# A change to a kernel

A Trainium2 kernel in raw Bass. Each change is traced through the code before it is run; then its result is given, and at the end why.

## The inputs

From the reference program:

~~~python
kernel_name = 'mk_metaformer_d1_conv_nhwc1024_r4_d81d26'
~~~

The reference program's inputs, by name, type and shape:

~~~text
x: float32 [1, 64, 32, 256]
L0_conv_pairs: float32 [1, 32, 32, 32]
L0_conv_ln_m_g: float32 [64]
L0_conv_ln_m_b: float32 [64]
L0_conv_ln_p_g: float32 [32]
L0_conv_ln_p_b: float32 [32]
L0_conv_Wq: float32 [64, 64]
L0_conv_Wk: float32 [64, 64]
L0_conv_Wv: float32 [64, 64]
L0_conv_Wg: float32 [64, 64]
L0_conv_bg: float32 [64]
L0_conv_Wb: float32 [32, 8]
L0_conv_Wo: float32 [64, 64]
L0_conv_bo: float32 [64]
L0_ffn_router_w: float32 [256, 8]
L0_ffn_router_b: float32 [8]
L0_ffn_gate_w: float32 [8, 256, 512]
L0_ffn_gate_b: float32 [8, 512]
L0_ffn_up_w: float32 [8, 256, 512]
L0_ffn_up_b: float32 [8, 512]
L0_ffn_down_w: float32 [8, 512, 256]
L0_ffn_down_b: float32 [8, 256]
~~~

## The kernel

This version passes the check below. Parts that the changes do not touch are left out, as marked.

~~~python
import concourse.bass as bass
from concourse import mybir
from contextlib import ExitStack
D_MODEL = 64
N_SEQ = 32
L_COL = 256
HEADS = 8
D_HEAD = D_MODEL // HEADS
P_DIM = 32
EXPERTS = 8
FF = 512
P = 128
N_HALF = N_SEQ // 2
QUADS = N_HALF // 4
L_HALF = L_COL // 2
GROUP = 4
CHUNK = 16
PAIR = 2 * CHUNK
PAIRS = L_COL // PAIR
TOK = CHUNK * N_SEQ
VCOL = D_HEAD + 1
Q_SCALE = float(D_HEAD) ** -0.5
TOKENS = D_MODEL * N_SEQ
TILES = TOKENS // P
TOP_K = 2
SLOTS = P
BLOCKS = (TOKENS * TOP_K + EXPERTS * (SLOTS - 1)) // SLOTS
BODY = (BLOCKS - 3) // 4
W_EXP = 2 * 2 * FF + (FF // P) * L_COL
W_PIECE = W_EXP // 3
ASSIGN = TILES * TOP_K
PIECES = 4
PIECE = ASSIGN // PIECES
EPS_COL = 1e-6
EPS_TOK = 1e-5
def build(nc, x, pairs, ln_m_g, ln_m_b, ln_p_g, ln_p_b, Wq, Wk, Wv, Wg, bg, Wb, Wo, bo,
# ... lines 37 to 40 left out
    with ctx:
        def sb(name, shape, dt=fp32):
# ... lines 43 to 57 left out
        att_t = sb("att_t", [P, TOK])
# ... lines 59 to 66 left out
        bias_t = sb("bias_t", [64, 2 * P], fp16)
        pick = sb("pick", [64, P], fp16)
        head_mask = sb("head_mask", [P, GROUP])
        kb_head = sb("kb_head", [P, GROUP])
# ... lines 71 to 78 left out
        before = k_lo[:, 384:512]
        banks = ctx.enter_context(nc.psum_tensor("bank", [P, 8, 512], fp32))
        bank = [banks[:, i, :] for i in range(8)]
        order = (0, 2, 1, 3)
# ... lines 83 to 117 left out
        g_col, b_col, bo_col, bg_col, qb_col, kb_col, vb_col, gb_col = (small[:, 144 + i:145 + i] for i in range(8))
# ... lines 119 to 124 left out
        rw_sb = small[:, 192:208].rearrange("p (c e) -> p c e", c=2)
        rb_row = small[:, 208:216]
        spare_row = small[:, 216:217]
# ... lines 128 to 136 left out
        ws_flat = w_stage[:].rearrange("p k w -> p (k w)")
        def two(flat, at, size, dt=None, parts=None):
# ... lines 139 to 161 left out
        iota_f = att_t[:, 128:256]
        r_thr = att_t[:, 256:272].bitcast(i32)
        thr_f = att_t[:, 272:288]
        r_tid = att_t[:, 288:304].bitcast(i32)
        tid_f = att_t[:, 304:320]
        r_rev = att_t[:, 320:328].bitcast(i32)
        rev_f = att_t[:, 328:336]
        an_flat = att_n[:].rearrange("p u c v -> p (u c v)")
        at_flat = att
        r_logit = an_flat[:, 0:128].rearrange("p (n e) -> p n e", n=TILES)
        r_top = an_flat[:, 128:384].rearrange("p (k n e) -> p k n e", k=TOP_K, n=TILES)
        r_mark = an_flat[:, 384:512].rearrange("p (n e) -> p n e", n=TILES)
# ... lines 174 to 182 left out
        r_cum, r_base = g_pre[:, 480:488], g_pre[:, 488:496]
# ... lines 184 to 186 left out
        r_ints = q_hi.bitcast(i32)
        r_wh, r_wl = q_lo[:, 0:ASSIGN], q_lo[:, ASSIGN:2 * ASSIGN]
        r_ecmp = g_pre[:, 0:BLOCKS * EXPERTS].rearrange("p (b e) -> p b e", b=BLOCKS)
        r_tab = k_lo.bitcast(fp32)
        ga_flat = gate[:].rearrange("p a b -> p (a b)")
        t_gather, t_scatter, t_expert = (ga_flat[:, 64 * i:64 * i + BLOCKS].bitcast(i32) for i in range(3))
# ... lines 193 to 196 left out
            def step(ins):
                ins.then_inc(signal, 1)
                count[0] += 1
                eng.wait_ge(signal, count[0])
                return count[0]
            return step
        names = """
            const_p const_v z_in0 z_in1 dve_step x_in0 x_in1 x_in2 x_in3 par_in pairs_in pair_par_in r_in
# ... lines 205 to 211 stand in the diff
            rw_ready rt_ps rt_sb logit_ps lt_ready lt_ps rs_ready xn_act xn_pool rows_out x1_out
            route_p sel_ready route_ps shift_ready prob_ready den_ready wfirst_ready w_ready
            block_ready values_pool place_ready tab_ps tables_ready bias_rows up_rows zero_ready pad_out
# ... lines 215 to 221 left out
        def _(sp):
# ... lines 223 to 226 left out
            for h in range(2):
                rows = slice(64 * h, 64 * h + 64)
                for k, w in enumerate((Wq, Wk, Wv, Wg)):
                    sp.dma_start(w_raw[rows, 64 * k:64 * k + 64], w).then_inc(s["par_in"], 16)
                for col, v in ((g_col, ln_m_g), (b_col, ln_m_b), (bo_col, bo), (bg_col, bg)):
                    sp.dma_start(col[rows, :], v.rearrange("(d a) -> d a", a=1)).then_inc(s["par_in"], 16)
                sp.dma_start(wo_half[rows, :], Wo).then_inc(s["par_in"], 16)
            sp.dma_start(rw_sb, router_w.rearrange("(c p) e -> p c e", p=P)).then_inc(s["r_in"], 16)
            sp.dma_start(rb_row, router_b.partition_broadcast(P)).then_inc(s["r_in"], 16)
            def load_weights(e):
                parts = (gate_w[e].rearrange("(c p) i -> p c i", p=P), up_w[e].rearrange("(c p) i -> p c i", p=P),
                         down_w[e].rearrange("(c p) l -> p c l", p=P))
                for k in range(3):
                    if e >= 1:
                        if k < 2:
                            sp.wait_ge(s["w_hi_done"], 2 * (e - 1) + k + 1)
                        sp.wait_ge(s["w_lo_done"], 3 * (e - 1) + k + 1)
                    c = 2 if k < 2 else 4
                    sp.dma_start(w_stage[:, k, :].rearrange("p (c i) -> p c i", c=c),
# ... lines 246 to 252 stand in the diff
                    .then_inc(s[f"z_in{j % 2}"], 16)
            load_weights(0)
            sp.wait_ge(s["zst_act"], QUADS - 1)
            sp.wait_ge(s["zst_dve"], 1)
# ... lines 257 to 263 left out
            for part in range(2):
                sp.wait_ge(s["x1_ready"], 1 + PAIRS // 2 * (part + 1))
                cols = slice(L_HALF * part, L_HALF * (part + 1))
                for h in range(2):
                    sp.dma_start(o_view[h, :, :, cols], x_rows[64 * h:64 * h + 64, :, cols])\
                        .then_inc(s["x1_out"], 16)
            sp.wait_ge(s["zero_ready"], 1)
            sp.dma_start(out[TOKENS:TOKENS + SLOTS, :], ws_flat[:, 0:L_COL]).then_inc(s["pad_out"], 16)
            sp.dma_start(down_b_all, down_b.rearrange("e l -> (e l)").partition_broadcast(P)).then_inc(s["bias_rows"], 16)
            r_view = token_rows.rearrange("(d h n) l -> h d n l", h=2, n=N_HALF)
            for part in range(2):
                if part == 0:
                    sp.wait_ge(s["xn_act"], TILES // 2)
                else:
                    sp.wait_ge(s["xn_act"], TILES - 4)
                    sp.wait_ge(s["xn_pool"], 4)
# ... lines 280 to 283 left out
            sp.wait_ge(s["x1_out"], 64)
            sp.wait_ge(s["rt_ps"], 2 * (TILES // 4))
            sp.dma_start(gate_b_all, gate_b.rearrange("e i -> (e i)").partition_broadcast(P)).then_inc(s["bias_rows"], 16)
            sp.wait_ge(s["rows_out"], 64)
            up_rows = up_b.rearrange("e i -> (e i)")
            for part in range(2):
                if part == 1:
                    sp.wait_ge(s["x_got0"], 16)
                half = slice(EXPERTS * FF // 2 * part, EXPERTS * FF // 2 * (part + 1))
                sp.dma_start(up_b_all[:, half], up_rows[half].partition_broadcast(P)).then_inc(s["up_rows"], 16)
            def turn_hidden(b):
                if b >= 2:
                    sp.wait_ge(s["y_ps"], b - 1)
                sp.wait_ge(s["hh_ready"], b + 1)
                sp.dma_start_transpose(t_hi[b % 2], h_hi[b % 2]).then_inc(s[f"th_in{b % 2}"], 16)
                sp.wait_ge(s["hl_ready"], b + 1)
                sp.dma_start_transpose(t_lo[b % 2], h_lo[b % 2]).then_inc(s[f"tl_in{b % 2}"], 16)
            for b in range(BLOCKS - 1):
                turn_hidden(b)
            sp.wait_ge(s["x1_out"], 64)
            sp.wait_ge(s["pad_out"], 16)
            for i in range(2):
                sp.wait_ge(s[f"y_landed{i}"], 16 * ((BLOCKS + 1 - i) // 2))
        @block.gpsimd
        def _(pool):
            const = steps(pool, s["const_p"])
# ... lines 310 to 315 left out
            for h in range(2):
                rows = pick[32 * h:32 * h + 32, :].rearrange("p (u n) -> p u n", u=4)
# ... lines 318 to 335 left out
            pool.wait_ge(s["pair_v"], 1)
# ... lines 337 to 340 left out
            def split_weights():
                prep(pool.tensor_tensor(w_lo[0:64, :], w_fold[0:64, :], w_hi[0:64, :], ALU.subtract))
                for b in range(2):
                    rows = slice(64 * b, 64 * b + 64)
# ... lines 345 to 348 left out
            for k in range(0, 2 * QUADS, 2):
                pool.wait_ge(s["zhi_ready"], k + 1)
                pool.tensor_tensor(z_parts[k][:, :, 1, :], z_tok[k].rearrange("p (t d) -> p t d", t=8),
                                   z_parts[k][:, :, 0, :], ALU.subtract).then_inc(s["zlo_pool"], 1)
            def gate_plus_one(j):
                pool.wait_ge(s["gate_ready"], j + 1)
                pool.tensor_scalar(gate[:, j % 2, :], gate[:, j % 2, :], 1.0, None, ALU.add).then_inc(s["gate_one"], 1)
            def weights_low(e, pieces):
                for k in pieces:
# ... lines 358 to 360 left out
                    pool.tensor_tensor(lo, w_stage[:, k, :], hi, ALU.subtract).then_inc(s["w_lo_done"], 1)
            def weights_split(e):
# ... lines 363 to 369 left out
                pool.tensor_tensor(lo, w_stage[:, k, :], hi, ALU.subtract).then_inc(s["w_lo_done"], 1)
# ... lines 371 to 402 left out
            for n in range(TILES - 4, TILES):
                pool.tensor_scalar(xn[:, n, :], x_rows[:, n, :], mv[:, n, 0:1], rs_col[:, n:n + 1],
                                   ALU.subtract, ALU.mult).then_inc(s["xn_pool"], 1)
            pool.wait_ge(s["prob_ready"], 1)
            pool.tensor_scalar(r_den, r_exp, 1.0, None, ALU.add).then_inc(s["den_ready"], 1)
# ... lines 408 to 413 left out
            for piece in range(PIECES):
                if piece == PIECES // 2:
                    pool.tensor_tensor(r_values[:, TILES:, 0:BLOCKS], r_block[:, TILES:, :],
                                       tid_f.unsqueeze(2).broadcast_to([P, TILES, BLOCKS]), ALU.mult)                        .then_inc(s["values_pool"], 1)
                cols = slice(PIECE * piece, PIECE * (piece + 1))
                for part, w in ((1, r_wh), (2, r_wl)):
                    pool.tensor_tensor(r_values[:, cols, BLOCKS * part:BLOCKS * (part + 1)], r_block[:, cols, :],
                                       w[:, cols].unsqueeze(2).broadcast_to([P, PIECE, BLOCKS]), ALU.mult)\
                        .then_inc(s["values_pool"], 1)
            pool.wait_ge(s["tables_ready"], 1)
            pool.wait_ge(s["rows_out"], 64)
            pool.wait_ge(s["x1_out"], 64)
            pool.wait_ge(s["pad_out"], 16)
            def gather(b):
                if b >= 2:
                    pool.wait_ge(s["xt_ps"], b - 1)
                pool.indirect_dma_start(xg[b % 2], None, token_rows,
                                        bass.IndirectOffsetOnAxis(t_gather[:, b:b + 1], 0))\
                    .then_inc(s[f"x_got{b % 2}"], 16)
            def scatter(b):
# ... lines 434 to 440 left out
                pool.indirect_dma_start(out, bass.IndirectOffsetOnAxis(t_scatter[:, b:b + 1], 0), yw[b % 2], None,
                                        compute_op=ALU.add).then_inc(s[f"y_landed{b % 2}"], 16)
# ... lines 443 to 451 left out
        def _(pe):
            def keep_warm(count, free_bank=bank[7]):
                for _ in range(count):
                    pe.matmul(free_bank[:], ident_h[:], ones_h[:].unsqueeze(1).broadcast_to([P, 4, P]),
                              start=True, stop=True)
            def fold_vectors():
# ... lines 458 to 463 left out
                for c in range(2):
                    mm = pe.matmul(bank[7][:, 8:16], minus_mean, rw_sb[:, c, :], start=(c == 0), stop=(c == 1))
# ... lines 466 to 472 stand in the diff
                    mm = pe.matmul(out_v[:, :, i % 8], pr[1][rows, i % 8, :], wb_sb[rows, :], start=True, stop=True)
                mm.then_inc(s["pe_bias"], 1)
            def centre(k):
                h, q = stages[k]
                if k < QUADS:
                    pe.wait_ge(s["xcol_act"] if q == 1 else s["xcol_dve"], {0: 4, 2: 8, 1: 4, 3: 10}[q])
# ... lines 479 to 485 stand in the diff
                    mm = pe.matmul(bank[k][:, P * i:P * i + P], x_col[q][i][:, L_HALF * h:L_HALF * h + L_HALF],
                                   center, start=True, stop=True)
                mm.then_inc(s["cen_ready"], 1)
            def stack_tokens(k):
# ... lines 490 to 497 stand in the diff
                                      ident_h[:])
# ... lines 499 to 510 stand in the diff
                if first:
                    pe.wait_ge(s["w_prep"], N_PREP)
                    pe.wait_ge(s["zst_act"], QUADS - 1)
                    pe.wait_ge(s["zst_dve"], 1)
# ... lines 515 to 531 left out
            def gates(j, z):
                pe.wait_ge(s["k_ready"], GROUP * (j + 1))
                for w, st in ((w_hi, True), (w_lo, False)):
                    for c in range(2):
                        mm = pe.matmul(bank[5][64 * c:64 * c + 64, :], w[:, 192:256],
                                       z[:, TOK * c:TOK * c + TOK]
                                       .rearrange("p (q u n) -> p u q n", q=4, u=4), start=st, stop=not st)
# ... lines 539 to 545 stand in the diff
                        pe.matmul(bank[2 * c + g], pick[:],
                                  bias_t[:, P * g:P * g + P].unsqueeze(1).broadcast_to([64, 4, P]),
                                  start=True, stop=False, skip_group_check=True)
                for q in range(4):
                    for u in range(4):
                        i = 4 * q + u
                        for c in range(2):
                            for g in range(2):
                                r0 = 64 * c + 32 * g
                                mm = pe.matmul(bank[2 * c + g][32 * u:32 * u + 32, P * q:P * q + P],
                                               q_sb[par][r0:r0 + 32, 32 * i:32 * i + 32],
                                               k_exp[r0:r0 + 32, :, 32 * i:32 * i + 32],
                                               start=False, stop=True, skip_group_check=True)
                mm.then_inc(s["s_ps"], 1)
# ... lines 560 to 587 left out
            def pe_step(j, par, first=False):
# ... lines 589 to 598 left out
                scores(j + 1, 1 - par)
                gates(j + 1, z)
# ... lines 601 to 612 stand in the diff
                pe_step(2 * i + 2, 0)
            def router_tokens(c, k):
# ... lines 615 to 674 left out
            expert_reg = [pe.alloc_register(f"pe_expert{i}") for i in range(4)]
            def load_expert(b, at):
                pe.reg_load(expert_reg[at], t_expert[0:1, bass.ds(b, 1)])
            def weights_of(at):
                return pe.snap(expert_reg[at], min_val=0, max_val=EXPERTS - 1) * (2 * W_EXP)
            def tokens_in(turn, par, first=False):
                b = 2 * turn + par
                pe.wait_ge(s[f"x_got{par}"], 16 * (turn + 1))
# ... lines 683 to 700 left out
            def down(turn, par, e, first=False, last=False):
# ... lines 702 to 704 left out
                else:
                    pe.wait_ge(s[f"th_in{par}"], 16 * (turn + 1))
# ... lines 707 to 709 left out
                for hs, w in ((t_hi, 0), (t_hi, 1), (t_lo, 0)):
                    if hs is t_lo:
                        if last:
                            pe.wait_ge(s["hl_ready"], b + 1)
                        else:
                            pe.wait_ge(s[f"tl_in{par}"], 16 * (turn + 1))
                    for c in range(4):
                        mm = pe.matmul(YB[:, 0:L_COL], hs[par][:, c, :],
                                       w_exp[:, w * W_EXP + 2 * W_PIECE + c * L_COL:][:, bass.ds(e, L_COL)],
                                       start=(n == 0), stop=(n == 11))
                        n += 1
                mm.then_inc(s["y_ps"], 1)
# ... lines 722 to 732 stand in the diff
            for b in range(3):
                load_expert(b, b)
# ... lines 735 to 761 left out
        def _(act):
            for i in range(4):
                rows = slice(32 * i, 32 * i + 32)
                act.dma_start(pr[0][rows, :, :], pairs[0, :, 8 * i:8 * i + 8, :]).then_inc(s["pairs_in"], 16)
            for i in range(4):
                rows = slice(32 * i, 32 * i + 32)
                act.dma_start(pair_g[rows, :], ln_p_g.rearrange("(c a) -> c a", a=1)).then_inc(s["pair_par_in"], 16)
                act.dma_start(pair_b[rows, :], ln_p_b.rearrange("(c a) -> c a", a=1)).then_inc(s["pair_par_in"], 16)
                act.dma_start(wb_sb[rows, :], Wb).then_inc(s["pair_par_in"], 16)
# ... lines 771 to 779 left out
            def squared(k):
                act.wait_ge(s["cen_ready"], k + 1)
                if k >= QUADS:
                    act.wait_ge(s["sum_ready"], k - QUADS + 1)
                act.activation(squares[k % QUADS], bank[k], ACT.Square, scale=1.0 / 8).then_inc(s["sq_ready"], 1)
            def token_roots(h):
                act.wait_ge(s["sum_ready"], QUADS * (h + 1))
                act.activation(sd_all[h], sum_tok[h], ACT.Sqrt, bias=eps_tok).then_inc(s["root_out"], 1)
            def high_parts(k):
                act.wait_ge(s["ztok_ready"], k + 1)
                act.activation(z_parts[k][:, :, 0, :], z_tok[k].rearrange("p (t d) -> p t d", t=8),
                               ACT.Copy).then_inc(s["zhi_ready"], 1)
            def stack_out(k):
                h, q = stages[k]
                act.wait_ge(s["ztr_ready"], k + 1)
# ... lines 795 to 804 stand in the diff
            for k in range(QUADS - 1):
                stack_out(k)
            def values_out(j):
# ... lines 808 to 812 left out
                for u in range(GROUP):
                    rows = slice(32 * u, 32 * u + 32)
                    act.activation(v_tile[j % 2][rows, :, :, u, 0:D_HEAD],
                                   bank[4][rows, :].rearrange("p (t h c) -> p t h c", t=8, h=HEADS),
                                   ACT.Copy).then_inc(s["v_ready"], 1)
            def gate_tanh(j):
                act.wait_ge(s["g_ps"], j + 1)
                if j >= 2:
                    act.wait_ge(s["gated_ready"], j - 1)
                act.activation(gate[:, j % 2, :], bank[5], ACT.Tanh, bias=gb_col, scale=0.5)\
# ... lines 823 to 828 stand in the diff
                    .then_inc(s["q_ready"], 1)
            def keys_out(j):
# ... lines 831 to 833 left out
                for h in range(GROUP):
                    act.activation(k_exp[:, h, :], bank[5 if j else 1], ACT.Identity, bias=kb_head[:, h:h + 1],
                                   scale=head_mask[:, h:h + 1]).then_inc(s["k_ready"], 1)
# ... lines 837 to 839 left out
            def weights_high(e, k):
                act.wait_ge(s[f"w_in{k}"], 16 * (e + 1))
                act.activation(w_exp[:, bass.ds(e * 2 * W_EXP + k * W_PIECE, W_PIECE)], w_stage[:, k, :],
                               ACT.Copy).then_inc(s["w_hi_done"], 1)
            def act_step(j):
                more = j + 1 < PAIRS
# ... lines 846 to 851 left out
                weights_high(j, 0)
                if more:
# ... lines 854 to 866 stand in the diff
                act.wait_ge(s["rt_ps"], 4 * c + k + 1)
                act.activation(x_t[c][k], bank[k][:], ACT.Copy).then_inc(s["rt_sb"], 1)
# ... lines 869 to 883 left out
            act.activation(logit_t, bank[4][:], ACT.Copy).then_inc(s["lt_ready"], 1)
# ... lines 885 to 890 left out
            def tokens_high(b, par, first=False):
# ... lines 892 to 894 left out
                act.activation(x_hi[par], bank[4][:, 0:L_COL].rearrange("p (c t) -> p c t", c=2),
                               ACT.Copy).then_inc(s["xh_ready"], 1)
# ... lines 897 to 901 left out
            def hidden_high(b):
                par = b % 2
                if b == BLOCKS - 1:
                    act.wait_ge(s["ht_ps"], 1)
                    act.wait_ge(s["y_ps"], b - 1)
                    act.activation(t_hi[par], bank[5][:].rearrange("p (c t) -> p c t", c=4),
                                   ACT.Copy).then_inc(s["hh_ready"], 1)
# ... lines 909 to 912 left out
                act.activation(h_hi[par], h_sb[par], ACT.Copy).then_inc(s["hh_ready"], 1)
# ... lines 914 to 935 left out
        def _(dve):
# ... lines 937 to 973 left out
            def statistics(rows, done):
                for n in rows:
                    dve.bn_stats(bn[:, n, :], x_rows[:, n, :]).then_inc(s["stats_ready"], 1)
                dve.wait_ge(s["stats_ready"], done + len(rows))
# ... lines 978 to 986 left out
            dve.wait_ge(s["pair_par_in"], 12 * 16)
            dve.tensor_scalar(pr[1], pr[1], pair_g, pair_b, ALU.mult, ALU.add).then_inc(s["pair_v"], 1)
            rsqrt(1, rs_col, mv[:, :, 1], EPS_COL, sd_col, tmp_col, None)
            dve.scalar_tensor_tensor(out=neg_mean, in0=mv[:, :, 0], scalar=-1.0, in1=rs_col, op0=ALU.mult,
                                     op1=ALU.mult).then_inc(s["negm_ready"], 1)
            def columns(q, count=4):
                for i in range(count):
                    n = 4 * q + i
                    dve.tensor_scalar(x_col[q][i], x_rows[:, n, :], mv[:, n, 0:1], rs_col[:, n:n + 1],
                                      ALU.subtract, ALU.mult).then_inc(s["xcol_dve"], 1)
# ... lines 997 to 1021 stand in the diff
                    dve.tensor_reduce(sum_tok[h][:, 8 * (k % QUADS):8 * (k % QUADS) + 8],
                                      squares[k % QUADS].rearrange("p (t d) -> p t d", t=8),
                                      AX.X, ALU.add).then_inc(s["sum_ready"], 1)
            def token_norms(h):
                dve.wait_ge(s["sum_ready"], QUADS * (h + 1))
                rsqrt(2 + h, rs_tok[h], sum_tok[h], EPS_TOK, sd_all[h], tmp_tok[h], None)
                for k in range(QUADS * h, QUADS * (h + 1)):
                    r = rs_tok[h][:, 8 * (k % QUADS):8 * (k % QUADS) + 8].unsqueeze(2).broadcast_to([P, 8, D_MODEL])
                    dve.tensor_tensor(z_tok[k].rearrange("p (t d) -> p t d", t=8),
                                      bank[k].rearrange("p (t d) -> p t d", t=8), r,
                                      ALU.mult).then_inc(s["ztok_ready"], 1)
            def low_part(k):
                dve.wait_ge(s["zhi_ready"], k + 1)
                dve.tensor_tensor(z_parts[k][:, :, 1, :], z_tok[k].rearrange("p (t d) -> p t d", t=8),
                                  z_parts[k][:, :, 0, :], ALU.subtract).then_inc(s["zlo_dve"], 1)
            def stack_out(k):
                h, q = stages[k]
                dve.wait_ge(s["ztr_ready"], k + 1)
# ... lines 1040 to 1051 stand in the diff
            def row_maxes(j, c):
                dve.wait_ge(s["s_ps"], j + 1)
                dve.tensor_reduce(maxes[:, c, :], banks[:, 2 * c:2 * c + 2, :].rearrange("p g (a m) -> p (g a) m", m=N_SEQ),
                                  AX.X, ALU.max).then_inc(s["max_ready"], 1)
            def soften(j, c):
# ... lines 1057 to 1059 left out
                rows = "p g (a m) -> p (g a) m"
                dve.tensor_tensor(s_exp[:, c, :, :].rearrange(rows, m=N_SEQ),
                                  banks[:, 2 * c:2 * c + 2, :].rearrange(rows, m=N_SEQ),
                                  maxes[:, c, :].unsqueeze(2).broadcast_to([P, 2 * CHUNK, N_SEQ]),
                                  ALU.subtract).then_inc(s["sub_ready"], 1)
            def turn(j, c):
# ... lines 1066 to 1070 left out
            def normalise(j, c):
# ... lines 1072 to 1078 left out
                dve.tensor_tensor(att_n[:, :, c, :].rearrange("p u (h d) -> p u h d", h=HEADS), av[:, :, :, 0:D_HEAD],
                                  rd.unsqueeze(3).broadcast_to([P, 4, HEADS, D_HEAD]),
                                  ALU.mult).then_inc(s["norm_ready"], 1)
            def apply_gate(j):
# ... lines 1083 to 1086 left out
                dve.scalar_tensor_tensor(out=att_t[:], in0=bank[7], scalar=vb_col, in1=gate[:, j % 2, :],
                                         op0=ALU.add, op1=ALU.mult).then_inc(s["gated_ready"], 1)
            def add_rows(j):
                dve.wait_ge(s["wo_ps"], j + 1)
                dst = x_rows[:, :, PAIR * j:PAIR * (j + 1)]
                dve.scalar_tensor_tensor(out=dst, in0=bank[7].rearrange("p (l n) -> p n l", l=PAIR),
                                         scalar=bo_col, in1=dst, op0=ALU.add, op1=ALU.add).then_inc(s["x1_ready"], 1)
            def dve_step(j):
# ... lines 1095 to 1103 left out
                turn(j, 0)
                soften(j, 1)
# ... lines 1106 to 1113 stand in the diff
            normalise(PAIRS - 1, 0)
            normalise(PAIRS - 1, 1)
            dve.memset(rw_pad, 0.0).then_inc(s["rw_ready"], 1)
            dve.wait_ge(s["rw_ready"], 1)
            dve.tensor_copy(rw_pad[:, :, 0:EXPERTS], rw_sb).then_inc(s["rw_ready"], 1)
# ... lines 1119 to 1137 left out
            step(dve.tensor_copy(rev_f, r_rev))
            rsqrt(4, rs_col, mv[:, :, 1], EPS_TOK, sd_col, tmp_col, None)
            dve.scalar_tensor_tensor(out=neg_mean, in0=mv[:, :, 0], scalar=-1.0, in1=rs_col,
                                     op0=ALU.mult, op1=ALU.mult).then_inc(s["rs_ready"], 1)
            step(dve.tensor_copy(spare_row, small_i[:, 0:1]))
            step(dve.tensor_scalar(spare_row, spare_row, float(TOKENS + 1), None, ALU.add))
            dve.wait_ge(s["lt_ps"], 1)
            all_experts = [P, TILES, EXPERTS]
            rev_b = rev_f.unsqueeze(1).broadcast_to(all_experts)
            by_tile = bank[6][:].rearrange("p (t k e) -> p k t e", t=4, k=4)[:, :, :, 0:EXPERTS]
            step(dve.tensor_tensor(r_logit.rearrange("p (k t) e -> p k t e", k=4), by_tile,
                                   rs_col.rearrange("p (k t) -> p k t", k=4).unsqueeze(3)
# ... lines 1150 to 1162 left out
            dve.tensor_tensor_scan(r_incl, r_keep, r_sel, 0.0, ALU.mult, ALU.add).then_inc(s["sel_ready"], 1)
            dve.tensor_tensor(r_exp, r_m2, r_m1, ALU.subtract).then_inc(s["shift_ready"], 1)
            dve.wait_ge(s["route_ps"], 1)
            step(dve.tensor_tensor(r_cmp, bank[3][:, 128:136].unsqueeze(2).broadcast_to([P, EXPERTS, TILES]),
                                   thr_f.unsqueeze(1).broadcast_to([P, EXPERTS, TILES]), ALU.is_gt))
            step(dve.tensor_reduce(r_nb, r_cmp, AX.X, ALU.add))
            step(dve.tensor_tensor_scan(r_cum, r_one8, r_nb, 0.0, ALU.mult, ALU.add))
            step(dve.tensor_tensor(r_base, r_cum, r_nb, ALU.subtract))
            step(dve.scalar_tensor_tensor(out=r_slot.rearrange("p (e n) -> p e n", e=EXPERTS),
                                          in0=r_base.unsqueeze(2).broadcast_to([P, EXPERTS, TILES]),
                                          scalar=float(SLOTS),
                                          in1=bank[3][:, 0:128].rearrange("p (e n) -> p e n", e=EXPERTS),
                                          op0=ALU.mult, op1=ALU.add))
            slot_v = r_slot.rearrange("p (e n) -> p n e", e=EXPERTS)
            for k in range(TOP_K):
                step(dve.tensor_tensor(r_tmp[:, k], r_top[:, k], slot_v, ALU.mult))
            step(dve.tensor_reduce(r_slots, r_tmp.rearrange("p k n e -> p (k n) e"), AX.X, ALU.add))
# ... lines 1180 to 1182 left out
            step(dve.tensor_scalar(r_ints[:, 64:96], r_ints[:, 0:32], 7, None, ALU.logical_shift_right))
            step(dve.tensor_copy(r_b, r_ints[:, 64:96]))
            dve.tensor_tensor(r_block, iota_f[:, 0:BLOCKS].unsqueeze(1).broadcast_to([P, ASSIGN, BLOCKS]),
                              r_b.unsqueeze(2).broadcast_to([P, ASSIGN, BLOCKS]), ALU.is_equal)\
                .then_inc(s["block_ready"], 1)
            dve.wait_ge(s["block_ready"], 1)
            step(dve.tensor_scalar(r_ints[:, 32:64], r_ints[:, 0:32], SLOTS - 1, None, ALU.bitwise_and))
            step(dve.tensor_copy(r_p, r_ints[:, 32:64]))
            step(dve.tensor_tensor(r_values[:, 0:TILES, 0:BLOCKS], r_block[:, 0:TILES, :],
                                   tid_f.unsqueeze(2).broadcast_to([P, TILES, BLOCKS]), ALU.mult))
            for piece in range(PIECES):
                cols = slice(PIECE * piece, PIECE * (piece + 1))
                dve.tensor_tensor(r_place[:, cols, :], iota_f.unsqueeze(1).broadcast_to([P, PIECE, P]),
# ... lines 1196 to 1199 left out
            step(dve.tensor_reduce(r_tab[:, 0:BLOCKS], r_ecmp, AX.X, ALU.add))
            step(dve.tensor_scalar(t_expert, r_tab[:, 0:BLOCKS], EXPERTS - 1.0, None, ALU.min))
            dve.wait_ge(s["tab_ps"], 1)
            tok = bank[4][:, 0:BLOCKS]
            empty = r_tab[:, 128:128 + BLOCKS]
            step(dve.tensor_scalar(t_gather, tok, -1.0, 0.0, ALU.add, ALU.max))
            step(dve.tensor_scalar(empty, tok, 0.0, spare_row, ALU.is_equal, ALU.mult))
            step(dve.tensor_reduce(t_weight, bank[4][:, BLOCKS:3 * BLOCKS].rearrange("p (s b) -> p b s", s=2),
                                   AX.X, ALU.add))
# ... lines 1209 to 1222 stand in the diff
            def tokens_low(b, par, first=False):
# ... lines 1224 to 1231 stand in the diff
                    dve.wait_ge(s["silu_ready"], b - 1)
                dve.tensor_tensor(g_sum[par], bank[2 * par][:], gate_b_all[:, bass.ds(e * FF, FF)], ALU.add)\
# ... lines 1234 to 1238 left out
            def gated(b, par, first=False):
# ... lines 1240 to 1243 left out
                dve.tensor_tensor(h_sb[par], g_silu[par], u_sum[par], ALU.mult).then_inc(s["h_ready"], 1)
            def hidden_low(turn, par, first=False):
                b = 2 * turn + par
                dve.wait_ge(s["hh_ready"], b + 1)
                if not first:
                    dve.wait_ge(s[f"tl_in{par}"], 16 * turn)
                dve.tensor_tensor(h_lo[par], h_sb[par], h_hi[par], ALU.subtract).then_inc(s["hl_ready"], 1)
            def last_hidden_low(b, par):
                dve.wait_ge(s["hh_ready"], b + 1)
                dve.tensor_tensor(t_lo[par], bank[5][:].rearrange("p (c t) -> p c t", c=4), t_hi[par],
                                  ALU.subtract).then_inc(s["hl_ready"], 1)
            def down_bias(b, par, e, first=False):
# ... lines 1256 to 1275 stand in the diff
            dve.wait_ge(s["bias_rows"], 32)
            gate_bias(0, 0, e0, first=True)
            dve.wait_ge(s["up_rows"], 32)
# ... lines 1279 to 1297 stand in the diff
        'L0_ffn_down_w', 'L0_ffn_down_b']
def kernel(**inputs):
# ... lines 1300 to 1309 left out
    args.append(nc.dram_tensor("out_dram", (TOKENS + SLOTS, L_COL), _mybir.dt.float32, kind="ExternalOutput").ap())
# ... lines 1311 to 1313 left out
~~~

## The check

Each version is built for the chip and then run in the instruction-level simulator with its race detector on. The run must end, and the outputs must be finite and agree with the reference within bounds. A version can fail by a data race, a semaphore race, a deadlock, NaN or inf, wrong values, a read of memory that it has not written, or a refusal by the build. The simulator fills memory that was never written with NaN and refuses most reads of bytes that still belong to an earlier tile.

## Change 1, to the kernel above

~~~diff
--- before.py
+++ after.py
@@ -205,7 +205,7 @@
             w_in0 w_in1 w_in2 w_prep ones_ready pair_v pool_pair root_out table_loaded
             stats_ready mean_ready negm_ready xcol_dve xcol_act cen_ready sq_ready sum_ready pair_stats
             ztok_ready zhi_ready zlo_pool zlo_dve ztr_ready zst_act zst_dve
-            pe_prep pe_bias vec_copied bias_copied
+            pe_prep pe_bias vec_copied bias_high bias_copied
             q_ps k_ps v_ps g_ps s_ps av_ps at_ps wo_ps
             q_ready k_ready max_ready sub_ready exp_ready et_ready v_ready
             rden_ready norm_ready gate_ready gate_one gated_ready x1_ready w_hi_done w_hi_pool w_lo_done
@@ -246,7 +246,8 @@
                                  parts[k]).then_inc(s[f"w_in{k}"], 16)
             def copy_tokens(j):
                 if j == 4:
-                    sp.wait_ge(s["zst_dve"], 1 + QUADS)
+                    sp.wait_ge(s["zst_dve"], 3)
+                    sp.wait_ge(s["zst_act"], QUADS + 1)
                 if j >= 4:
                     sp.wait_ge(s["g_ps"], j - 1)
                 sp.dma_start(z_pair[j % 2], z_flat[:, PAIR * N_SEQ * j:PAIR * N_SEQ * (j + 1)])\
@@ -466,7 +467,6 @@
                 mm.then_inc(s["pe_prep"], 1)
             def pair_bias():
                 pe.wait_ge(s["pair_v"], 2)
-                pe.wait_ge(s["pair_par_in"], 12 * 16)
                 for i in range(N_SEQ):
                     rows = slice(32 * (i // 8), 32 * (i // 8) + 32)
                     out_v = bank[6][rows, 0:64].rearrange("p (h i) -> p h i", i=8)
@@ -479,7 +479,7 @@
                     if q == 3:
                         pe.wait_ge(s["xcol_act"], 6)
                 if k == QUADS + 2:
-                    pe.wait_ge(s["bias_copied"], 8)
+                    pe.wait_ge(s["bias_copied"], 4)
                 if k == QUADS + 3:
                     pe.wait_ge(s["vec_copied"], 1)
                 for i in range(4):
@@ -490,8 +490,10 @@
                 pe.wait_ge(s["zlo_dve"] if k % 2 else s["zlo_pool"], k // 2 + 1)
                 if k >= QUADS:
                     pe.wait_ge(s["ztok_ready"], 2 * QUADS)
-                if k >= QUADS + 2:
-                    pe.wait_ge(s["zst_dve"], k - QUADS)
+                if k == QUADS + 2:
+                    pe.wait_ge(s["zst_dve"], 2)
+                if k == QUADS + 3:
+                    pe.wait_ge(s["zst_act"], QUADS)
                 dst = stacked[k].bitcast(fp16)
                 for t in range(8):
                     mm = pe.transpose(dst[:, P * t:P * t + P], z_parts[k][:, t, :, :].rearrange("p s d -> p (s d)"),
@@ -499,12 +501,17 @@
                 mm.then_inc(s["ztr_ready"], 1)
             pe.wait_ge(s["const_p"], N_CONST)
             pe.wait_ge(s["const_v"], N_CENTER)
+            pe.wait_ge(s["pair_v"], 1)
+            keep_warm(12)
             pair_bias()
+            for k in range(QUADS):
+                centre(k)
             fold_vectors()
-            for k in range(2 * QUADS):
+            for k in range(QUADS, 2 * QUADS - 1):
                 centre(k)
             for k in range(QUADS):
                 stack_tokens(k)
+            centre(2 * QUADS - 1)
             def tokens_of(j, par):
                 return z_flat[:, PAIR * N_SEQ * j:PAIR * N_SEQ * (j + 1)] if isinstance(j, int) else z_pair[par]
             def project(j, z, first=False):
@@ -539,7 +546,9 @@
                 mm.then_inc(s["g_ps"], 1)
             def scores(j, par, first=False):
                 pe.wait_ge(s["k_ready"], GROUP * (j + 1))
-                if not first:
+                if first:
+                    pe.wait_ge(s["bias_copied"], 4)
+                else:
                     pe.wait_ge(s["sub_ready"], 2 * j)
                 for c in range(2):
                     for g in range(2):
@@ -601,12 +610,13 @@
                 attend(j, 1, par)
             z = tokens_of(0, 0)
             project(0, z, first=True)
+            keep_warm(12, bank[3])
+            scores(0, 0, first=True)
             pe.wait_ge(s["ztok_ready"], 2 * QUADS)
             values(0, z)
+            gates(0, z)
             for k in range(QUADS, 2 * QUADS):
                 stack_tokens(k)
-            scores(0, 0, first=True)
-            gates(0, z)
             pe_step(0, 0, first=True)
             with pe.Fori(0, PAIRS // 2 - 1) as i:
                 pe_step(2 * i + 1, 1)
@@ -722,11 +732,10 @@
             def pe_block(turn, k, first=False, more=True):
                 n, par = 2 * turn + k % 2, k % 2
                 e1 = weights_of(k)
-                if more:
-                    load_expert(n + 1, (k + 1) % 4)
                 hidden(n, par, 0, e1)
                 if more:
                     tokens_in(turn + par, 1 - par)
+                    load_expert(n + 1, (k + 1) % 4)
                 hidden(n, par, 1, e1)
                 down(turn - 1, par, weights_of((k + 2) % 4), first=first)
             pe.wait_ge(s["tables_ready"], 1)
@@ -795,10 +804,18 @@
                 act.activation(z_stack_v[:, h, :, :, 4 * q:4 * q + 4],
                                stacked[k].bitcast(fp16).rearrange("p (i h l) -> p l h i", i=4, h=2),
                                ACT.Copy).then_inc(s["zst_act"], 1)
+            def bias_high():
+                act.wait_ge(s["pe_bias"], 1)
+                bias_v = bias_t[0:32, :].rearrange("p (h i) -> p h i", i=N_SEQ)
+                for i in range(4):
+                    rows, cols = slice(32 * i, 32 * i + 32), slice(8 * i, 8 * i + 8)
+                    act.activation(bias_v[:, :, cols], bank[6][rows, 0:64].rearrange("p (h i) -> p h i", i=8),
+                                   ACT.Copy).then_inc(s["bias_high"], 1)
+            bias_high()
             for k in range(QUADS):
                 squared(k)
             token_roots(0)
-            for k in range(QUADS, 2 * QUADS):
+            for k in range(QUADS, 2 * QUADS - 1):
                 squared(k)
             for k in range(QUADS):
                 high_parts(k)
@@ -823,6 +840,8 @@
                     .then_inc(s["gate_ready"], 1)
             def queries_out(j):
                 act.wait_ge(s["q_ps"], j + 1)
+                if j == 0:
+                    act.wait_ge(s["vec_copied"], 1)
                 if j >= 2:
                     act.wait_ge(s["s_ps"], j - 1)
                 act.activation(q_sb[j % 2], bank[4 if j else 0], ACT.Identity, bias=qb_col, scale=Q_SCALE)\
@@ -854,13 +873,16 @@
                     values_out(j + 1)
                     gate_tanh(j + 1)
                 weights_high(j, 1)
-            token_roots(1)
+            squared(2 * QUADS - 1)
             queries_out(0)
             keys_out(0)
+            token_roots(1)
             for k in range(QUADS, 2 * QUADS):
                 high_parts(k)
             values_out(0)
             gate_tanh(0)
+            stack_out(QUADS + 1)
+            stack_out(QUADS + 3)
             for j in range(PAIRS):
                 act_step(j)
             def tokens_out(c, k):
@@ -997,25 +1019,12 @@
             columns(0)
             columns(2)
             columns(3, 2)
-            dve.wait_ge(s["pe_bias"], 1)
             bias_v = [bias_t[32 * i:32 * i + 32, :].rearrange("p (h i) -> p h i", i=N_SEQ) for i in range(2)]
-            for i in range(4):
-                rows, cols = slice(32 * i, 32 * i + 32), slice(8 * i, 8 * i + 8)
-                dve.tensor_copy(bias_v[0][:, :, cols], bank[6][rows, 0:64].rearrange("p (h i) -> p h i", i=8))\
-                    .then_inc(s["bias_copied"], 1)
-            dve.wait_ge(s["bias_copied"], 4)
+            dve.wait_ge(s["bias_high"], 4)
             for i in range(4):
                 rows, cols = slice(32 * i, 32 * i + 32), slice(8 * i, 8 * i + 8)
                 dve.tensor_tensor(bias_v[1][:, :, cols], bank[6][rows, 0:64].rearrange("p (h i) -> p h i", i=8),
                                   bias_v[0][:, :, cols], ALU.subtract).then_inc(s["bias_copied"], 1)
-            dve.wait_ge(s["pe_prep"], 1)
-            step(dve.tensor_scalar(qb_col, bank[7][:, 0:1], Q_SCALE, None, ALU.mult))
-            step(dve.tensor_copy(kb_col, bank[7][:, 1:2]))
-            step(dve.tensor_scalar(kb_head[:], head_mask[:], kb_col, None, ALU.mult))
-            step(dve.tensor_copy(vb_col, bank[7][:, 2:3]))
-            step(dve.tensor_scalar(gb_col, bank[7][:, 3:4], bg_col, 0.5, ALU.add, ALU.mult))
-            dve.tensor_tensor(rw_sb, rw_sb, bank[7][:, 8:16].unsqueeze(1).broadcast_to([P, 2, EXPERTS]),
-                              ALU.add).then_inc(s["vec_copied"], 1)
             def token_sums(h):
                 for k in range(QUADS * h, QUADS * (h + 1)):
                     dve.wait_ge(s["sq_ready"], k + 1)
@@ -1040,12 +1049,22 @@
                 dve.tensor_copy(z_stack_v[:, h, :, :, 4 * q:4 * q + 4],
                                 stacked[k].bitcast(fp16).rearrange("p (i h l) -> p l h i", i=4, h=2))\
                     .then_inc(s["zst_dve"], 1)
+            def copy_vectors():
+                dve.wait_ge(s["pe_prep"], 1)
+                step(dve.tensor_scalar(qb_col, bank[7][:, 0:1], Q_SCALE, None, ALU.mult))
+                step(dve.tensor_copy(kb_col, bank[7][:, 1:2]))
+                step(dve.tensor_scalar(kb_head[:], head_mask[:], kb_col, None, ALU.mult))
+                step(dve.tensor_copy(vb_col, bank[7][:, 2:3]))
+                step(dve.tensor_scalar(gb_col, bank[7][:, 3:4], bg_col, 0.5, ALU.add, ALU.mult))
+                dve.tensor_tensor(rw_sb, rw_sb, bank[7][:, 8:16].unsqueeze(1).broadcast_to([P, 2, EXPERTS]),
+                                  ALU.add).then_inc(s["vec_copied"], 1)
             token_sums(0)
             token_norms(0)
             low_part(1)
             low_part(3)
+            copy_vectors()
+            stack_out(3)
             token_sums(1)
-            stack_out(3)
             token_norms(1)
             low_part(5)
             low_part(7)
@@ -1106,8 +1125,8 @@
                 if j >= 1:
                     add_rows(j - 1)
                 turn(j, 1)
-            for k in range(QUADS, 2 * QUADS):
-                stack_out(k)
+            stack_out(QUADS)
+            stack_out(QUADS + 2)
             dve.sem_inc(s["x1_ready"], 1)
             for j in range(PAIRS):
                 dve_step(j)
@@ -1209,14 +1228,12 @@
             dve.scalar_tensor_tensor(out=t_scatter, in0=empty, scalar=-1.0, in1=tok, op0=ALU.add, op1=ALU.add)\
                 .then_inc(s["tables_ready"], 1)
             dve.wait_ge(s["tables_ready"], 1)
-            before_e, past = r_tab[:, 40:40 + BLOCKS], r_tab[:, 80:80 + BLOCKS]
+            before_e = r_tab[:, 40:40 + BLOCKS]
             halves, ints = [r_tab[:, 168 + 40 * i:168 + 40 * i + BLOCKS] for i in range(2)], r_ints[:, 128:128 + BLOCKS]
             step(dve.tensor_tensor(r_ecmp, r_ecmp, r_nb.unsqueeze(1).broadcast_to([P, BLOCKS, EXPERTS]), ALU.mult))
             step(dve.tensor_reduce(before_e, r_ecmp, AX.X, ALU.add))
-            step(dve.tensor_scalar(past, iota_f[:, 0:BLOCKS], r_cum[:, EXPERTS - 1:EXPERTS], 0.0, ALU.subtract, ALU.max))
             for i in range(2):
-                step(dve.scalar_tensor_tensor(out=ints, in0=before_e, scalar=1.0 - i, in1=past,
-                                              op0=ALU.add, op1=ALU.add))
+                step(dve.tensor_scalar(ints, before_e, 1.0 - i, None, ALU.add))
                 step(dve.tensor_scalar(ints, ints, 1, None, ALU.logical_shift_right))
                 step(dve.tensor_copy(halves[i], ints))
                 dve.tensor_scalar(t_landed[i], halves[i], 16.0, 16.0, ALU.mult, ALU.max).then_inc(s["landed_ready"], 1)
@@ -1224,8 +1241,11 @@
                 dve.wait_ge(s["xh_ready"], b + 1)
                 dve.tensor_tensor(x_lo[par], bank[4][:, 0:L_COL].rearrange("p (c t) -> p c t", c=2), x_hi[par],
                                   ALU.subtract).then_inc(s["xl_ready"], 1)
-            def expert_of(b):
-                return dve.value_load(t_expert[0:1, bass.ds(b, 1)], min_val=0, max_val=EXPERTS - 1)
+            expert_reg = [dve.alloc_register(f"dve_expert{i}") for i in range(4)]
+            def load_expert(b, at):
+                dve.reg_load(expert_reg[at], t_expert[0:1, bass.ds(b, 1)])
+            def expert_of(at):
+                return dve.snap(expert_reg[at], min_val=0, max_val=EXPERTS - 1)
             def gate_bias(b, par, e, first=False):
                 dve.wait_ge(s["gu_ps"], 2 * b + 1)
                 if not first:
@@ -1256,20 +1276,24 @@
                 dve.wait_ge(s["y_ps"], b + 1)
                 dve.tensor_tensor(y_sum[par], bank[6][:, 0:L_COL], down_b_all[:, bass.ds(e * L_COL, L_COL)], ALU.add)\
                     .then_inc(s["yadd_ready"], 1)
-            def dve_block(turn, par, first=0, more=True):
-                n = 2 * turn + par
+            def dve_block(turn, k, first=0, more=True):
+                n, par = 2 * turn + k % 2, k % 2
                 if first <= 1:
                     hidden_low(turn + par - 1, 1 - par, first=(first == 1))
                 else:
                     hidden_low(turn + par - 1, 1 - par, first=True)
-                e = expert_of(n)
+                e = expert_of(k)
                 gate_bias(n, par, e, first=(first == 2))
                 if more:
                     tokens_low(n + 1, 1 - par)
                 up_bias(n, par, e)
+                if more:
+                    load_expert(n + 1, (k + 1) % 4)
                 gated(n, par, first=(first == 2))
                 if first <= 1:
-                    down_bias(n - 2, par, expert_of(n - 2))
+                    down_bias(n - 2, par, expert_of((k + 2) % 4))
+            for b in range(2):
+                load_expert(b, b)
             tokens_low(0, 0)
             tokens_low(1, 1)
             e0 = expert_of(0)
@@ -1279,19 +1303,19 @@
             up_bias(0, 0, e0)
             gated(0, 0, first=True)
             dve_block(0, 1, first=2)
-            dve_block(1, 0, first=1)
-            dve_block(1, 1)
+            dve_block(1, 2, first=1)
+            dve_block(1, 3)
             dve_block(2, 0)
             dve_block(2, 1)
             with dve.Fori(0, BODY - 1) as i:
-                dve_block(2 * i + 3, 0)
-                dve_block(2 * i + 3, 1)
+                dve_block(2 * i + 3, 2)
+                dve_block(2 * i + 3, 3)
                 dve_block(2 * i + 4, 0)
                 dve_block(2 * i + 4, 1)
-            dve_block(BLOCKS // 2, 0, more=False)
-            down_bias(BLOCKS - 2, 1, expert_of(BLOCKS - 2))
+            dve_block(BLOCKS // 2, 2, more=False)
+            down_bias(BLOCKS - 2, 1, expert_of(1))
             last_hidden_low(BLOCKS - 1, 0)
-            down_bias(BLOCKS - 1, 0, expert_of(BLOCKS - 1))
+            down_bias(BLOCKS - 1, 0, expert_of(2))
 _INS = ['x', 'L0_conv_pairs', 'L0_conv_ln_m_g', 'L0_conv_ln_m_b', 'L0_conv_ln_p_g', 'L0_conv_ln_p_b', 'L0_conv_Wq',
         'L0_conv_Wk', 'L0_conv_Wv', 'L0_conv_Wg', 'L0_conv_bg', 'L0_conv_Wb', 'L0_conv_Wo', 'L0_conv_bo',
         'L0_ffn_router_w', 'L0_ffn_router_b', 'L0_ffn_gate_w', 'L0_ffn_gate_b', 'L0_ffn_up_w', 'L0_ffn_up_b',
~~~

### Trace

1. The diff, hunk by hunk.
- Names: adds semaphore `bias_high`.
- SP `copy_tokens(4)`: waits `zst_dve` 3 and `zst_act` 5.
- PE `pair_bias`: drops the `pair_par_in` wait. `centre(6)`: `bias_copied` 4.
- PE `stack_tokens`: k=6 waits `zst_dve` 2, k=7 waits `zst_act` 4.
- PE order: `keep_warm(12)` on bank 7, `pair_bias`, `centre(0..3)`, `fold_vectors`, `centre(4..6)`, stacks 0..3, `centre(7)`. After `project(0)`: `keep_warm` on bank 3, scores, values, gates, stacks 4..7.
- PE `pe_block`: `load_expert` moves later.
- ACT: `bias_high` writes `bias_t[0:32]`; `squared(7)` and `token_roots(1)` move; `queries_out(0)` waits `vec_copied`; ACT takes stacks 5 and 7.
- DVE: high bias copy removed; `copy_vectors` moved; stacks are 3, 4, 6.
- DVE tables: `past` removed from `t_landed`.
- DVE experts: four registers replace `value_load`.

2. Pair bias. Are `wb_sb` and `pr[1]` ready without `pair_par_in`? DVE executes `wait_ge(s["pair_par_in"], 12 * 16)` before the `tensor_scalar` that makes the second increment of `pair_v`. PE still waits `pair_v` 2, so the weights are ordered through DVE. Pool waits `pair_v` 1 as well; its following lines are left out.

3. `bias_high`. ACT waits `pe_bias` 1, reads bank 6 and writes fp16 SBUF `[32, 8, 8]` blocks. Four blocks cover 8 x 32 = 256 columns of rows 0..31. DVE waits `bias_high` 4, then reads bank 6 and writes rows 32..63, giving `bias_copied` 4. ACT and DVE therefore never read bank 6 together, which the Trainium skill's PSUM page calls a collision. PE next writes bank 6 in `centre(6)`, after `bias_copied` 4. `scores(0)` reads `bias_t` after the same count. Closed.

4. Bank 7. `keep_warm` and `fold_vectors` are both PE, and matmuls complete in program order. DVE `copy_vectors` waits `pe_prep`, reads bank 7 and ends with `vec_copied`. `centre(7)` waits `vec_copied` 1 before overwriting it. ACT reads `qb_col`, `kb_head` and `gb_col` only after its own `vec_copied` wait. The producer of `ones_h` for the early `keep_warm` is left out; the waits on `const_p` and `const_v` stand before it.

5. Can the new order deadlock? ACT `squared(6)` needs `cen_ready` 7, and `centre(6)` needs only DVE's bias subtraction. `squared(4..6)` need `sum_ready` 1..3 from `token_sums(0)`. Then ACT makes the high parts 0..3 after `token_norms(0)`, DVE makes low parts 1 and 3, PE stacks 0..3, DVE reaches `copy_vectors`, and `centre(7)` runs. ACT `stack_out(0..2)` then `squared(7)` sees `cen_ready` 8 and `sum_ready` 4. DVE `stack_out(3)` needs `ztr_ready` 4 and no later ACT work. `token_sums(1)` then gets `sq_ready` 8. No cycle.

6. The middle of the chain. PE `project(0)` waits `zst_act` 3 and `zst_dve` 1, supplied by stacks 0, 1, 2 and 3. ACT drains q and k, then `token_roots(1)` feeds `token_norms(1)`. PE `values(0)` waits `ztok_ready` 8 before bank 4; `gates(0)` follows with bank 5. ACT high parts 4..7 come before `values_out(0)`, and each waits only for `ztok_ready`. No cycle here either.

7. Does `keep_warm(12, bank[3])` hit a live bank? `project` has waited for `zst_dve` 1, which is `stack_out(3)`. Centre 3 was consumed before that stack. `scores(0)` then overwrites banks 0..3 after `k_ready` 4, when ACT has read q in bank 0 and k in bank 1.

8. Stacks now come after scores: could stacks 4..7 overwrite banks 0..3? The definition of `stacked` is left out. In the earlier order scores followed these stacks with only a `k_ready` wait, and the kernel passed, so stacks in banks 0..3 would have collided there. Values in bank 4 and gates in bank 5 exclude those banks by the same argument. Banks 6 and 7 remain, reused every second stack. The old waits match that: `zst_dve` 2 is stack 4, 3 is stack 5.

9. New counts. DVE order 3, 4, 6: stack 4 makes `zst_dve` 2, which k=6 awaits. ACT order 0, 1, 2, 5, 7: stack 5 makes `zst_act` 4, which k=7 awaits. Final counts 3 and 5 equal SP's waits at j=4. The first attention writes after ACT's stack 7 come through exp and DVE `turn`; ACT is FIFO and its `act_step(0)` follows the stacks.

10. DVE experts. Registers 0 and 1 hold blocks 0 and 1. Block 1 loads 2 at index 2; block 2 (k=2) loads 3 at 3 and biases block 0 from register 0; block 3 loads 4 at 0 and biases block 1 from register 1. A middle trip, i=3: n=18, k=2, loads 19 at 3, and biases 16 from register 0. BODY is 9, so i runs 0..7; the last block is n=37, k=1, loading 38 at 2. Then block 38 uses 2, and down biases use 0 for 36, 1 for 37, 2 for 38. Correct.

11. PE `load_expert` still writes index `(k + 1) % 4`, while `down` uses `(k + 2) % 4` and the current block uses k. The next block reads it after the load. Closed.

12. `past`. For a used block, `iota - r_cum[last]` is negative, so `past` was 0 and nothing changes. For blocks past the last used one, say T=36 used of 39, old thresholds covered b blocks; new ones stay at T. `halves` for b=37 become 18 and 18, so block 36's scatter need not have landed. All slots there are empty, and `t_scatter` is `spare_row - 1`, on the face of it the pad rows from TOKENS on. Two such accumulating scatters can then touch the same pad rows.

13. Does step 12 fail the check? The Trainium skill's DMA page says unordered accumulates to the same bytes lose additions. The addends should be zero-weight, and rows from TOKENS on are padding beyond the tokens, so no wrong value follows. Whether a race is reported depends on how data-dependent rows are seen. Whole-tensor treatment is ruled out, as same-expert scatters already overlap in the passing kernel. Lines 434 to 440, which apply `t_landed`, are left out, so this remains open rather than certain. The count cannot hang: thresholds only fall.

14. Weighing. PSUM reuse, counts, register rotation and ordering all close. The riskiest new access is the past-block scatter into pad rows; only its harmlessness to token values closes, and a reported data race there is the one real way to fail. A second risk, stacks after scores, closes with the `zst_dve` 2 and `zst_act` 4 waits and the bank argument. A pass is forecast, with B as the alternative.

Verdict before the run: it passes the check (chance of passing: 64 in 100).

### Result

The version failed with a data race.

~~~text
RaceCondition: Single-core race (core 0)
READ(out_dram) without proper synchronization with prior op WRITE(out_dram) that updates y_landed1 to 304, but this READ only waited on y_landed1 >= 288. Both are SDMA packets (numbered per (queue, engine) ring, over the whole run, in the order their producers registered them): prior is packet #76 on SWDGE queue 0 (qPoolDynamic) engine 0; current is packet #77 on SWDGE queue 0 (qPoolDynamic) engine 0: same ring (engine 0), but no packet from #76 up to (not including) #77 carries DMB, and a bit on the later packet itself orders nothing before it. Remedy: DMB on the earlier packet (or one betwee [cut]
Prior Instruction I-1606 :  PL DMACopy out=[dt.float32@out_dram_set:[[256, 2176], [1, 256]]] in=[dt.float32@w_stage_set+1792:[[3072, 128], [1, 256]], dt.int32@gate_set+101:[[1024, 128], [1, 1]], R[Pool_last_index_1604]] queue=qPoolDynamic mode=Copy oob_is_err=True cce_op=AluOpType.add single_packet=False ant_dge_precooked=False  update:S[y_landed1]+=16
Current Instruction I-1630 :  PL DMACopy out=[dt.float32@out_dram_set:[[256, 2176], [1, 256]]] in=[dt.float32@w_stage_set+1536:[[3072, 128], [1, 256]], dt.int32@gate_set+102:[[1024, 128], [1, 1]], R[Pool_last_index_1628]] queue=qPoolDynamic mode=Copy oob_is_err=True cce_op=AluOpType.add single_packet=False ant_dge_precooked=False  update:S[y_landed0]+=16
~~~

## Trying a fix

Step 12 found this fault; step 13 left it open. `t_scatter` columns 101 and 102 are blocks 37 and 38. Without `past`, block 38 waits `y_landed1` 288, not 304, so its accumulating read of `out_dram` is unordered after block 37's write. The repair here counts preceding empty blocks.

~~~diff
--- before.py
+++ after.py
@@ -1229,10 +1229,12 @@
                 .then_inc(s["tables_ready"], 1)
             dve.wait_ge(s["tables_ready"], 1)
-            before_e = r_tab[:, 40:40 + BLOCKS]
+            before_e, past = r_tab[:, 40:40 + BLOCKS], r_tab[:, 80:80 + BLOCKS]
             halves, ints = [r_tab[:, 168 + 40 * i:168 + 40 * i + BLOCKS] for i in range(2)], r_ints[:, 128:128 + BLOCKS]
             step(dve.tensor_tensor(r_ecmp, r_ecmp, r_nb.unsqueeze(1).broadcast_to([P, BLOCKS, EXPERTS]), ALU.mult))
             step(dve.tensor_reduce(before_e, r_ecmp, AX.X, ALU.add))
+            step(dve.tensor_scalar(past, iota_f[:, 0:BLOCKS], r_cum[:, EXPERTS - 1:EXPERTS], 0.0, ALU.subtract, ALU.max))
             for i in range(2):
-                step(dve.tensor_scalar(ints, before_e, 1.0 - i, None, ALU.add))
+                step(dve.scalar_tensor_tensor(out=ints, in0=before_e, scalar=1.0 - i, in1=past,
+                                              op0=ALU.add, op1=ALU.add))
                 step(dve.tensor_scalar(ints, ints, 1, None, ALU.logical_shift_right))
                 step(dve.tensor_copy(halves[i], ints))
~~~

For block 38, `before_e` plus `past` is 38, so `halves[1]` is 19 and `t_landed[1]` is 304, the count of block 37. Every empty block again waits for all blocks before it, while used blocks keep their thresholds. The columns 80 to 118 of `r_tab` are clear of the other tables, and the counts never exceed earlier scatters. A fault hidden behind this late scatter could still show, but little of the program remains after it. Chance of passing: 92 in 100.

The patched version passed the check.

The run confirms that the restored `past` term gives the check the missing wait; the patched version was not run on a chip. It cures the fault for the check and gives up the shorter table arithmetic and the overlap of trailing empty blocks' scatters. Two wordings need correction. "`t_scatter` columns 101 and 102" are offsets into `gate_set`; the columns are 37 and 38. "the counts never exceed earlier scatters" is false for the first columns, where `16.0, 16.0, ALU.mult, ALU.max` gives at least 16; how those are used is left out. The lines that fill `r_ecmp` and that apply `t_landed` are also left out, so the sum of 38 and the wait for 304 rest on reading them from their uses and from the message. The patch puts back the arithmetic from before the change and leaves the rest of the change in place.

## Why change 1 failed

The rule is in the message and the Trainium skill's DMA page: an accumulate reads its destination and writes it later, so another access to the same bytes needs a wait on the earlier semaphore; a shared ring does not order that read after the earlier write. Where `tok` is 0, `t_scatter` is `spare_row - 1`, so the slot on a given partition goes to the same row in every empty block. Before the change, `past` made each empty block wait for all earlier scatters.

On a chip. Only the checker objects to this; by the code and the pages no harm to the result on a chip follows (not run).

The trace in hindsight. Step 12 reached the mechanism: "Two such accumulating scatters can then touch the same pad rows." Step 13 then weighed it by its values ("no wrong value follows") and left the race report open, although the check fails on an unordered overlap whatever the values.

Step 13 itself argued that whole-tensor treatment is excluded, since same-expert scatters already overlap in the passing kernel. That points to a checker that sees actual rows, and `spare_row` is one value per partition for all blocks, so empty blocks share rows exactly.

The number of used blocks, T, depends on the data and lies between 32 and 39. Two empty blocks suffice, which rounding over 8 experts makes plausible. Step 12's own example, T = 36 and b = 37, already shows a shortfall of one scatter. The reported wait for 288 fits T = 37: `halves[1]` is then 18, where block 38 needs 19. Step 14 ranked this as the one real risk and still forecast a pass. The numbers of steps 9 and 10, the stack counts and the register rotation, hold.

To carry over. When a change lowers the completion count that an accumulating scatter waits for, recompute the threshold of each block, padding blocks included, and check that it covers every earlier scatter that can name the same destination rows. Zero addends do not order the accesses.
